# Second layer norm: scale and shift fused into one ScalarE pass, with the last row groups moved to GpSimd and the table store and transposes re-synchronised

A Trainium2 kernel in raw Bass, reviewed for correctness before it was run.

## The reference

~~~python
import numpy as np
import jax
import jax.numpy as jnp
def _softmax(x, axis=-1):
    return jax.nn.softmax(x, axis=axis)
def _gelu(x):
    return jax.nn.gelu(x, approximate=True)
def _silu(x):
    return jax.nn.silu(x)
def _sigmoid(x):
    return jax.nn.sigmoid(x)
def _layernorm(x, axis=-1, eps=1e-05):
    m = jnp.mean(x, axis=axis, keepdims=True)
    v = jnp.var(x, axis=axis, keepdims=True)
    return (x - m) / jnp.sqrt(v + eps)
def _scatter_add(tgt, idx, src, axis=0):
    return tgt.at[idx].add(src)
def _segment_sum(src, seg, n):
    return jax.ops.segment_sum(src, seg, n)
kernel_name = 'mk_gnn_preln_d2_gnn_r8_997d68'
def setup_inputs(seed: int=0):
    np.random.seed(seed)
    _w = jnp.asarray
    def _rec_inputs():
        import jax
        import jax.numpy as jnp
        _gk = jax.random.key(seed)
        x = -0.000202 + 1 * jax.random.normal(jax.random.fold_in(_gk, 1), (6250, 128), jnp.float32)
        src = jax.random.randint(jax.random.fold_in(_gk, 2), (100000,), 0, 6250, jnp.int32)
        dst = jnp.minimum((6250 * jax.random.uniform(jax.random.fold_in(_gk, 3), (100000,)) ** 2.0).astype(jnp.int32), 49999)
        _o = jnp.argsort(dst, stable=True)
        src = src[_o]
        dst = dst[_o]
        edge_attr_128 = 7.68618e-05 + 1.00005 * jax.random.normal(jax.random.fold_in(_gk, 11), (100000, 128), jnp.float32)
        return (x, src, dst, edge_attr_128)
    x, src, dst, edge_attr_128 = _rec_inputs()
    def _L0_gnn_setup():
        import jax, jax.numpy as jnp
        import numpy as np
        N_NODES = 6250
        BN_EPS = 1e-05
        def _gine_layer(x, src, dst, edge_attr, W1l, b1l, gl, bl, W2l, b2l):
            msg = jax.nn.relu(x[src] + edge_attr)
            agg = jax.ops.segment_sum(msg, dst, num_segments=N_NODES)
            h = (x + agg) @ W1l + b1l
            mu = jnp.mean(h, axis=0)
            var = jnp.mean(jnp.square(h - mu), axis=0)
            h = (h - mu) * jax.lax.rsqrt(var + BN_EPS) * gl + bl
            h = jax.nn.relu(h)
            h = jax.nn.relu(h @ W2l + b2l)
            return jax.nn.relu(h)
        key = jax.random.key(seed)
        ks = jax.random.split(key, 10)
        n, e, d, L = (N_NODES, 62500, 128, 2)
        x = jax.random.normal(ks[0], (n, d), dtype=jnp.float32)
        edge_index = jax.random.randint(ks[1], (2, e), 0, n, dtype=jnp.int64)
        edge_attr = jax.random.normal(ks[2], (e, d), dtype=jnp.float32)
        W1 = jax.random.normal(ks[3], (L, d, d), dtype=jnp.float32) * 0.05
        b1 = jax.random.normal(ks[4], (L, d), dtype=jnp.float32) * 0.02
        gamma = 1.0 + 0.1 * jax.random.normal(ks[5], (L, d), dtype=jnp.float32)
        beta = 0.1 * jax.random.normal(ks[6], (L, d), dtype=jnp.float32)
        W2 = jax.random.normal(ks[7], (L, d, d), dtype=jnp.float32) * 0.05
        b2 = jax.random.normal(ks[8], (L, d), dtype=jnp.float32) * 0.02
        return {'x': x, 'edge_index': edge_index, 'edge_attr': edge_attr, 'W1': W1, 'b1': b1, 'gamma': gamma, 'beta': beta, 'W2': W2, 'b2': b2}
    _L0_gnn_all = _L0_gnn_setup()
    _L0_gnn_in = {k: v for k, v in _L0_gnn_all.items() if k in ('W1', 'b1', 'gamma', 'beta', 'W2', 'b2')}
    del _L0_gnn_all
    def _L1_gnn_setup():
        import jax, jax.numpy as jnp
        import numpy as np
        N_NODES = 6250
        N_EDGES = 100000
        D = 128
        def _gin_conv(x, edge_index, wA, bA, wB, bB, eps):
            src, dst = (edge_index[0], edge_index[1])
            agg = jax.ops.segment_sum(x[src], dst, num_segments=x.shape[0])
            h = (1.0 + eps) * x + agg
            h = jax.nn.relu(h @ wA.T + bA) @ wB.T + bB
            return h
        key = jax.random.key(seed)
        ks = jax.random.split(key, 8)
        std = 1.0 / np.sqrt(D)
        inp = {'features': jax.random.normal(ks[0], (N_NODES, D), dtype=jnp.float32), 'edge_index': jax.random.randint(ks[1], (2, N_EDGES), 0, N_NODES, dtype=jnp.int64), 'w1a': jax.random.normal(ks[2], (D, D), dtype=jnp.float32) * std, 'b1a': jnp.zeros((D,), dtype=jnp.float32), 'w1b': jax.random.normal(ks[3], (D, D), dtype=jnp.float32) * std, 'b1b': jnp.zeros((D,), dtype=jnp.float32), 'eps1': jnp.float32(0.0), 'w2a': jax.random.normal(ks[4], (D, D), dtype=jnp.float32) * std, 'b2a': jnp.zeros((D,), dtype=jnp.float32), 'w2b': jax.random.normal(ks[5], (D, D), dtype=jnp.float32) * std, 'b2b': jnp.zeros((D,), dtype=jnp.float32), 'eps2': jnp.float32(0.0)}
        return inp
    _L1_gnn_all = _L1_gnn_setup()
    _L1_gnn_in = {k: v for k, v in _L1_gnn_all.items() if k in ('w1a', 'b1a', 'w1b', 'b1b', 'eps1', 'w2a', 'b2a', 'w2b', 'b2b', 'eps2')}
    del _L1_gnn_all
    return {'x': x, 'src': src, 'dst': dst, 'edge_attr_128': edge_attr_128, 'L0_gnn_W1': _L0_gnn_in['W1'], 'L0_gnn_b1': _L0_gnn_in['b1'], 'L0_gnn_gamma': _L0_gnn_in['gamma'], 'L0_gnn_beta': _L0_gnn_in['beta'], 'L0_gnn_W2': _L0_gnn_in['W2'], 'L0_gnn_b2': _L0_gnn_in['b2'], 'L1_gnn_w1a': _L1_gnn_in['w1a'], 'L1_gnn_b1a': _L1_gnn_in['b1a'], 'L1_gnn_w1b': _L1_gnn_in['w1b'], 'L1_gnn_b1b': _L1_gnn_in['b1b'], 'L1_gnn_eps1': _L1_gnn_in['eps1'], 'L1_gnn_w2a': _L1_gnn_in['w2a'], 'L1_gnn_b2a': _L1_gnn_in['b2a'], 'L1_gnn_w2b': _L1_gnn_in['w2b'], 'L1_gnn_b2b': _L1_gnn_in['b2b'], 'L1_gnn_eps2': _L1_gnn_in['eps2']}
def reference(x, src, dst, edge_attr_128, L0_gnn_W1, L0_gnn_b1, L0_gnn_gamma, L0_gnn_beta, L0_gnn_W2, L0_gnn_b2, L1_gnn_w1a, L1_gnn_b1a, L1_gnn_w1b, L1_gnn_b1b, L1_gnn_eps1, L1_gnn_w2a, L1_gnn_b2a, L1_gnn_w2b, L1_gnn_b2b, L1_gnn_eps2):
    import jax
    import jax.numpy as jnp
    def _L0_gnn_ref(x, edge_index, edge_attr, W1, b1, gamma, beta, W2, b2):
        import jax, jax.numpy as jnp
        import numpy as np
        N_NODES = 6250
        BN_EPS = 1e-05
        def _gine_layer(x, src, dst, edge_attr, W1l, b1l, gl, bl, W2l, b2l):
            msg = jax.nn.relu(x[src] + edge_attr)
            agg = jax.ops.segment_sum(msg, dst, num_segments=N_NODES)
            h = (x + agg) @ W1l + b1l
            mu = jnp.mean(h, axis=0)
            var = jnp.mean(jnp.square(h - mu), axis=0)
            h = (h - mu) * jax.lax.rsqrt(var + BN_EPS) * gl + bl
            h = jax.nn.relu(h)
            h = jax.nn.relu(h @ W2l + b2l)
            return jax.nn.relu(h)
        src, dst = (edge_index[0], edge_index[1])
        L = W1.shape[0]
        for l in range(L):
            x = _gine_layer(x, src, dst, edge_attr, W1[l], b1[l], gamma[l], beta[l], W2[l], b2[l])
        return x
    def _L1_gnn_ref(features, edge_index, w1a, b1a, w1b, b1b, eps1, w2a, b2a, w2b, b2b, eps2):
        import jax, jax.numpy as jnp
        import numpy as np
        N_NODES = 6250
        N_EDGES = 100000
        D = 128
        def _gin_conv(x, edge_index, wA, bA, wB, bB, eps):
            src, dst = (edge_index[0], edge_index[1])
            agg = jax.ops.segment_sum(x[src], dst, num_segments=x.shape[0])
            h = (1.0 + eps) * x + agg
            h = jax.nn.relu(h @ wA.T + bA) @ wB.T + bB
            return h
        x = jax.nn.relu(_gin_conv(features, edge_index, w1a, b1a, w1b, b1b, eps1))
        x = _gin_conv(x, edge_index, w2a, b2a, w2b, b2b, eps2)
        return x
    edge_index = jnp.stack([src, dst])
    h = jnp.maximum(_layernorm(x, axis=-1), 0.0)
    x = x + _L0_gnn_ref(h, edge_index, edge_attr_128, L0_gnn_W1, L0_gnn_b1, L0_gnn_gamma, L0_gnn_beta, L0_gnn_W2, L0_gnn_b2)
    h = jnp.maximum(_layernorm(x, axis=-1), 0.0)
    x = x + _L1_gnn_ref(h, edge_index, L1_gnn_w1a, L1_gnn_b1a, L1_gnn_w1b, L1_gnn_b1b, L1_gnn_eps1, L1_gnn_w2a, L1_gnn_b2a, L1_gnn_w2b, L1_gnn_b2b, L1_gnn_eps2)
    return x
_drawn_inputs = setup_inputs
def setup_inputs(seed=0):
    import zlib
    import numpy as np
    out = dict(_drawn_inputs(seed))
    spreads = {'L1_gnn_b1a': (0.0, 0.8),
     'L1_gnn_b1b': (0.0, 0.447),
     'L1_gnn_b2a': (0.0, 0.8),
     'L1_gnn_b2b': (0.0, 0.8)}
    factors = {'edge_attr_128': 8.0,
     'L0_gnn_b1': 8.0,
     'L0_gnn_gamma': 6.108,
     'L0_gnn_beta': 2.954,
     'L0_gnn_b2': 3.635}
    for name, (base, spread) in spreads.items():
        noise = np.random.default_rng([zlib.crc32(name.encode()), seed]).standard_normal(out[name].shape)
        drawn = base * np.exp(spread * noise) if base else spread * noise
        out[name] = jnp.asarray(drawn.astype(out[name].dtype))
    for name, factor in factors.items():
        out[name] = (out[name] * factor).astype(out[name].dtype)
    return out
~~~

## The kernel before

This version passed the check below.

Parts that the change does not touch are left out, as marked.

~~~python
from contextlib import ExitStack
from itertools import accumulate, groupby
from math import sqrt
import concourse.bass as bass
from concourse import mybir
ALU = mybir.AluOpType
ACT = mybir.ActivationFunctionType
AX_X = mybir.AxisListType.X
F32 = mybir.dt.float32
I32 = mybir.dt.int32
I16 = mybir.dt.int16
F16 = mybir.dt.float16
BF16 = mybir.dt.bfloat16
U8 = mybir.dt.uint8
P = 128
NODES = 6250
EDGES = 100000
D = 128
ROW_BYTES = 4 * D
EPP = 4
SUP = P * EPP
SUPERS = -(-EDGES // SUP)
TAIL_START = EDGES - SUP
OVERLAP = SUPERS * SUP - EDGES
SLOTS = 4
TURNS = SUPERS // SLOTS
HALVES = (range(0, 2), range(2, SLOTS))
WINDOWS = len(HALVES)
PAIRED = SUPERS // 2
WIN = 160
BLOCKS = -(-NODES // P)
PADDED = BLOCKS * P
ACC = PADDED + WIN
GB = 4
GROUPS = -(-BLOCKS // GB)
FIRST = P
SECOND = SUPERS - FIRST
LAST_BLOCK = NODES - (BLOCKS - 1) * P
SKIP = 34
COUNTED = SKIP * SLOTS
CHUNKS = COUNTED * EPP
CW = 38
HALF = P // 2
HALVES_OF = 2 * CHUNKS
CB = BLOCKS * CW
CBANKS = -(-CB // 512)
IOTA = (CB // 2 + 3) // 4 * 4
CELL_PARTS = ((0, IOTA), (IOTA, CB))
# ... lines 49 to 63 left out
UNIT_SIZES = unit_sizes()
UNITS = len(UNIT_SIZES)
UNIT_END = list(accumulate(UNIT_SIZES))
UNIT_OF = [k for k, n in enumerate(UNIT_SIZES) for _ in range(n)]
PIECES = [[(0, P)] if UNIT_OF[2 * c] == UNIT_OF[2 * c + 1] else [(0, HALF), (HALF, P)] for c in range(CHUNKS)]
USED_AFTER = list(accumulate(map(len, PIECES)))
UNIT_USED = [USED_AFTER[(e - 1) // 2] - e % 2 for e in UNIT_END]
UNIT_RUNS = []
# ... lines 72 to 74 left out
KEPT_TURNS = TURNS - SKIP
LEFT_PAIRS = KEPT_TURNS // 2
UPG = 12
KEPT = (LEFT_PAIRS + 1) * UPG
RING = 3
XG = 3
CELL_RING = 6
EDGE_TURNS = 2 * TURNS
RAW_TURNS = 2
ROW_SLOT = 2
ROW_TURNS = (26, TURNS - 1)
ROW_START = 3
BY_SYNC = 6
ACT_GROUPS = ((0, 0), (0, 0))
BY_ACT = sum(map(sum, ACT_GROUPS))
ROW_STEP = BY_SYNC + BY_ACT
ROW_LOAD = 4
RAW_CHUNKS = SLOTS * EPP
LAYER_UNITS = [min((k for k in range(UNITS) if UNIT_END[k] % 2 == 0), key=lambda k: abs(UNIT_END[k] - CHUNKS)) + 1, UNITS]
LAYER_CHUNKS = [0] + [UNIT_END[k - 1] // 2 for k in LAYER_UNITS]
COUNT_TURNS = TURNS - 1 - RAW_TURNS
# ... lines 96 to 131 left out
MOST_CHUNKS = max(len(turn_chunks(n)) for n in range(EDGE_TURNS))
MOST_HOTS = max(len(turn_chunks(n)) + len(parted(turn_chunks(n))) for n in range(EDGE_TURNS))
SPLIT = [(0, 13), (13, 25), (25, 37), (37, BLOCKS)]
HALF_B = SPLIT[1][1]
PARTS = 3
LN_EPS = 1e-5
BN_EPS = 1e-5
LAYERS = 4
# ... lines 140 to 143 left out
assert CBANKS == 4 and UPG * CW <= 512 and HALF_B * UPG >= CELL_RING * BLOCKS // 2
def group_blocks(g):
    return range(g * GB, min((g + 1) * GB, BLOCKS))
def group_cols(g):
# ... lines 148 to 151 left out
def gnn_kernel(nc, x, src, dst, edge_attr, W1, b1, gamma, beta, W2, b2,
               w1a, b1a, w1b, b1b, eps1, w2a, b2a, w2b, b2b, eps2, out):
    with ExitStack() as ctx:
        ctx.enter_context(nc.allow_non_contiguous_dma(reason="columns of biases"))
        def sb(name, shape, dt=F32):
            return ctx.enter_context(nc.sbuf_tensor(name, shape, dt))
        def sem(name):
            return ctx.enter_context(nc.semaphore(name))
        count_store = nc.dram_tensor("count_store", [KEPT, P, CB], F16, kind="Internal").ap()
        table = nc.dram_tensor("node_table", [PADDED, D], F32, kind="Internal").ap()
# ... lines 162 to 202 left out
        cell_shift_f = chunk_f
        plan_f = sb("plan_f", [1, 4])
        plan_i = sb("plan_i", [1, 4], I32)
        use_counts = sb("use_counts", [P, 1])
        fit_max = sb("fit_max", [P, 1])
        cell_all = sb("cell_all", [P, CHUNKS])
        src_lo_all = sb("src_lo_all", [P, CHUNKS])
        rows_x = sb("rows_x", [P, BLOCKS, D])
        rows_h = sb("rows_h", [P, BLOCKS, D])
        acc = sb("acc", [P, ACC])
        hid_rows = hid[:, :].rearrange("p (b d) -> p b d", d=D)
        ln_tmp = sb("ln_tmp", [P, 3, BLOCKS])
        ln_neg_mean = sb("ln_neg_mean", [P, BLOCKS])
        ln_var = sb("ln_var", [P, BLOCKS])
        ln_rstd = sb("ln_rstd", [P, BLOCKS])
        bn_stats = sb("bn_stats", [P, GROUPS, 6])
        bn_mv = sb("bn_mv", [P, 2])
        bn_std = sb("bn_std", [P, 1])
        bn_scale = sb("bn_scale", [P, 1])
        bn_shift = sb("bn_shift", [P, 1])
        bn_tmp = sb("bn_tmp", [P, 1])
        idx = sb("idx", [P, 2, SLOTS, EPP], I32)
        xg = sb("xg", [P, XG, SLOTS, EPP, D])
        first_i = sb("first_i", [1, 2, WINDOWS], I32)
        hot = hid[:, 0:2 * SLOTS * EPP * WIN].rearrange("p (q u j w) -> p q u j w", q=2, u=SLOTS, j=EPP)
        late_hot = rows_h[:, :, :].rearrange("p b d -> p (b d)")[:, 0:2 * SLOTS * EPP * WIN].rearrange(
            "p (q c w) -> p q c w", q=2, w=WIN)
        cell_room = sb("cell_room", [P, max(UPG * HALF_B * CW, CELL_RING * CB)], F16)
        last_hot = cell_room[:, 0:2 * SLOTS * EPP * WIN].bitcast(F32).rearrange("p (u j w) -> p u j w", u=SLOTS, j=EPP)
        cells = cell_room[:, 0:CELL_RING * CB].rearrange("p (r c) -> p r c", c=CB)
        counts = [cell_room[:, 0:UPG * HALF_B * CW].rearrange("p (s c) -> p s c", s=UPG),
# ... lines 234 to 247 left out
        psG = ctx.enter_context(nc.psum_tensor("psG", [P, 4, 512], F32))
        psA = ctx.enter_context(nc.psum_tensor("psA", [P, 4, 512], F32))
# ... lines 250 to 270 left out
        flag_turned = sem("flag_turned")
        shift_turned = sem("shift_turned")
        flag_ready = sem("flag_ready")
        chunks_turned = sem("chunks_turned")
        cell_shift_ready = sem("cell_shift_ready")
        cell_shift_turned = sem("cell_shift_turned")
        rounds_ready = sem("rounds_ready")
        more_consts = sem("more_consts")
        plan_ready = sem("plan_ready")
        fit_step = sem("fit_step")
        fit_turned = sem("fit_turned")
        vec = sem("vec")
        ln_var_ready = sem("ln_var_ready")
        ln_std_ready = sem("ln_std_ready")
        centred = sem("centred")
        bias_added = sem("bias_added")
        rows_ready = sem("rows_ready")
        table_written = sem("table_written")
        cols_turned = sem("cols_turned")
        cols_ready = sem("cols_ready")
        first_done = sem("first_done")
        hid_ready = sem("hid_ready")
        bn_var_ready = sem("bn_var_ready")
        bn_std_ready = sem("bn_std_ready")
        bn_ready = sem("bn_ready")
        act_ready = sem("act_ready")
        second_done = sem("second_done")
        next_ready = sem("next_ready")
        rows_turned = sem("rows_turned")
        acc_scaled = sem("acc_scaled")
        resid_ready = sem("resid_ready")
# ... lines 302 to 330 left out
        cells_ready = sem("cells_ready")
        cells_used = sem("cells_used")
        count_evicted = sem("count_evicted")
        count_stored = [sem(f"count_stored{h}") for h in range(2)]
        idx_ready = [sem(f"idx_ready{q}") for q in range(2)]
        row_gathered = [[sem(f"row_gathered{q}_{h}") for h in range(WINDOWS)] for q in range(2)]
        counts_loaded = [sem(f"counts_loaded{h}") for h in range(2)]
        reduced = [sem(f"reduced{q}") for q in range(2)]
        added = sem("added")
        counts_used = [sem(f"counts_used{h}") for h in range(2)]
        products_out = sem("products_out")
        hot_ready = [sem(f"hot_ready{q}") for q in range(2)]
        table_b = table.rearrange("(b p) d -> p b d", p=P)
        LG = GROUPS
        PARAMS = 16 * (2 * 6 + 4 + 3 + 1 + 2)
        CENTRED = (GROUPS - 4, GROUPS)
        LAG = 2
        NSPLIT = len(SPLIT)
        CHUNK_ROWS = ((0, FIRST), (1, COUNTED - FIRST))
        STAT_COLS = ((0, 0, 0, 3, 2, 0), (1, 0, 3, 1, 0, 256), (2, 1, 0, 1, 1, 256), (3, 1, 1, 3, 3, 0))
        CHUNK_COLS = (((0, 0), (3, 400)), ((2, 0), (3, 432)))
        def load_rounds(eng):
            eng.wait_ge(rounds_ready, 1)
            return eng.value_load(plan_i[0:1, 0:1], min_val=1, max_val=BLOCKS)
        def load_plan(eng):
            eng.wait_ge(plan_ready, 2)
            return (eng.value_load(plan_i[0:1, 1:2], min_val=0, max_val=SKIP),
                    eng.value_load(plan_i[0:1, 2:3], min_val=LEFT_PAIRS, max_val=TURNS // 2),
                    eng.value_load(plan_i[0:1, 3:4], min_val=0, max_val=1))
        def attributes_of(n):
            e0 = n % TURNS * SLOTS * SUP
# ... lines 362 to 382 left out
        def _(sp):
# ... lines 384 to 392 left out
            for g in range(GROUPS):
                b0, nb = g * GB, len(group_blocks(g))
                if g < GROUPS - 1:
                    sp.dma_start(rows_x[:, b0:b0 + nb, :],
                                 x[b0 * P:(b0 + nb) * P, :].rearrange("(b p) d -> p b d", p=P)).then_inc(x_loaded[g], 16)
                else:
                    sp.dma_start(rows_x[0:LAST_BLOCK, b0, :], x[b0 * P:NODES, :]).then_inc(x_loaded[g], 16)
            load_indices(dst, 2, dst_loaded)
            for l in range(2):
# ... lines 402 to 422 left out
            def gather_rows(layer, t):
                for k, p, groups in row_runs(row_work(t)[0:BY_SYNC], ROW_LOAD):
                    if p < ROW_STEP:
                        sp.wait_ge(table_written, 16 * GROUPS * (layer + 1))
                        sp.wait_ge(summed, buffer_free(layer, k))
                    _, rows = nc.values_load_multi_w_load_instructions(
                        row_list(k, p, groups), [mybir.EngineType.SP], min_val=0, max_val=(NODES - 1) * ROW_BYTES,
                        skip_runtime_bounds_check_because="the load checks its address against the table itself")
                    for i, row in enumerate(rows):
                        r, j = p + i // EPP, i % EPP
                        sp.dma_start(row_slots[row_buffer(layer, k)][r:r + 1, j * D:(j + 1) * D].bitcast(U8),
                                     row_bytes(row)).then_inc(row_landed[k], 16)
            def store_table(version):
                for g in range(GROUPS):
                    b0, nb = g * GB, len(group_blocks(g))
                    sp.wait_ge(rows_ready, version * LG + g + 1)
                    sp.dma_start(table_b[:, b0:b0 + nb, :], rows_h[:, b0:b0 + nb, :]).then_inc(table_written, 16)
            def edges(layer):
                for n in range(layer * TURNS, (layer + 1) * TURNS):
                    for k in units_in(turn_chunks(n)):
                        sp.wait_ge(count_evicted, k + 1)
                        sp.dma_start(count_store[k], count_out[:, k % 2, :]).then_inc(count_stored[k % 2], 16)
                    gather_rows(layer, n % TURNS)
            def load_half(layer, k, h):
                group = 0 if isinstance(k, int) else sp.snap(k * use).with_bounds(min_val=0, max_val=LEFT_PAIRS)
                n = sp.snap(k + groups_before(layer, pairs) + 1)
                b = (slice(0, HALF_B * CW), slice(HALF_B * CW, CB))[h]
                sp.wait_ge(counts_used[h], n)
                sp.dma_start(counts[h][:, :, :],
                             count_store[bass.DynSlice(group * UPG, UPG), :, b].rearrange("s p c -> p s c")
                             ).then_inc(counts_loaded[h], 16)
# ... lines 454 to 479 left out
            for g in range(GROUPS):
                b0, nb = g * GB, len(group_blocks(g))
                sp.wait_ge(rows_ready, LAYERS * LG + g + 1)
                if g < GROUPS - 1:
                    sp.dma_start(out[b0 * P:(b0 + nb) * P, :].rearrange("(b p) d -> p b d", p=P),
                                 rows_h[:, b0:b0 + nb, :]).then_inc(out_written, 16)
                else:
                    sp.dma_start(out[b0 * P:NODES, :], rows_h[0:LAST_BLOCK, b0, :]).then_inc(out_written, 16)
            sp.wait_ge(out_written, 16 * GROUPS)
        @block.gpsimd
        def _(pool):
            nc.gpsimd.memset(rows_x[:, BLOCKS - 1, :], 0.0).then_inc(pad_cleared, 1)
            nc.gpsimd.memset(acc[:, PADDED:ACC], 0.0).then_inc(consts_made, 1)
            nc.gpsimd.memset(small_eps[:, :], LN_EPS).then_inc(consts_made, 1)
            nc.gpsimd.memset(ident[:, :], 0.0).then_inc(consts_made, 1)
            pool.wait_ge(consts_made, 3)
            nc.gpsimd.affine_select(out=ident[:, :], in_=ident[:, :], compare_op=ALU.not_equal, fill=1.0,
                                    base=0, pattern=[[-1, P]], channel_multiplier=1).then_inc(consts_made, 1)
            nc.gpsimd.iota(iota_c[:, :], pattern=[[1, IOTA]], base=0, channel_multiplier=0).then_inc(more_consts, 1)
            nc.gpsimd.iota(round_off[:, :], pattern=[[WIN, BLOCKS + 1]], base=0, channel_multiplier=0,
                           allow_small_or_imprecise_dtypes=True).then_inc(more_consts, 1)
            nc.gpsimd.memset(ones_row[:, :], 1.0).then_inc(more_consts, 1)
            nc.gpsimd.memset(half_rows[:, 0, 0:HALF], 1.0).then_inc(more_consts, 1)
            nc.gpsimd.memset(half_rows[:, 0, HALF:P], 0.0).then_inc(more_consts, 1)
            nc.gpsimd.memset(half_rows[:, 1, 0:HALF], 0.0).then_inc(more_consts, 1)
            nc.gpsimd.memset(half_rows[:, 1, HALF:P], 1.0).then_inc(more_consts, 1)
            pool.wait_ge(src_ready, 2)
            for layer in range(2):
                if layer == 1:
                    pool.wait_ge(table_written, 16 * GROUPS * 2)
                for n in range(layer * TURNS, (layer + 1) * TURNS):
                    if n == RAW_TURNS:
                        pool.wait_ge(table_written, 16 * GROUPS)
                    for u in range(SLOTS):
                        if by_rows(n, u):
                            continue
                        h = u // len(HALVES[0])
                        if n >= XG and u == min(v for v in HALVES[h] if not by_rows(n, v)):
                            pool.wait_ge(summed, (n - XG) * SLOTS + HALVES[h][-1] + 1)
                        for j in range(EPP):
                            s = (n % TURNS) * SLOTS + u
                            nc.gpsimd.indirect_dma_start(
                                xg[:, n % XG, u, j, :], None, x if n < RAW_TURNS else table,
                                bass.IndirectOffsetOnAxis(ap=src_all[:, s, j:j + 1], axis=0),
                            ).then_inc(gathered[n % XG][u], 16)
            rounds = load_rounds(pool)
            skipped, pairs, use = load_plan(pool)
            for layer in range(2, LAYERS):
                pool.wait_ge(table_written, 16 * GROUPS * (layer + 1))
                def turn(k, q):
                    m = pool.snap(k + uses_before(layer, q, pairs))
                    pool.wait_ge(idx_ready[q], pool.snap(k + groups_before(layer, pairs) + 1))
                    pool.wait_ge(reduced[q], pool.snap(m * rounds + 1))
                    pool.sem_inc(slots_opened, 1)
                    for u in range(SLOTS):
                        for j in range(EPP):
                            nc.gpsimd.indirect_dma_start(
                                xg[:, q, u, j, :], None, table,
                                bass.IndirectOffsetOnAxis(ap=idx[:, q, u, j:j + 1], axis=0),
                            ).then_inc(row_gathered[q][u // len(HALVES[0])], 16)
                with pool.Fori(0, pairs) as k:
                    turn(k, 0)
                    turn(k, 1)
                turn(pairs, 0)
        @block.scalar
        def _(act):
            act.sem_inc(products_out, 1)
            for half in range(2):
                rows = (FIRST, SECOND)[half]
                act.wait_ge(src_turned, half + 1)
                act.copy(src_all[:, half * FIRST:half * FIRST + rows, :].rearrange("p s j -> p j s"),
                         psG[:, half, :].rearrange("p (j s) -> p j s", j=EPP)[:, :, 0:rows]).then_inc(src_ready, 1)
            def norm_rows(q, version):
                act.wait_ge(ln_var_ready, q + 1)
                act.activation(ln_rstd[:, :], ln_var[:, :], ACT.Sqrt, bias=small_eps[:, 0:1]).then_inc(ln_std_ready, 1)
                if version > 0:
                    act.wait_ge(table_written, 16 * LG * version)
                for g in range(CENTRED[q]):
                    for b in group_blocks(g):
                        last = act.activation(rows_h[:, b, :], rows_x[:, b, :], ACT.Relu, bias=ln_neg_mean[:, b:b + 1])
                    last.then_inc(centred, 1)
            def centre_raw(n):
                act.wait_ge(raw_var_ready, n + 1)
                act.activation(raw_rstd, raw_var, ACT.Sqrt, bias=small_eps[:, 0:1]).then_inc(raw_std_ready, 1)
                for u in range(SLOTS):
                    for j in range(EPP):
                        c = u * EPP + j
                        last = act.activation(xg[:, n, u, j, :], xg[:, n, u, j, :], ACT.Relu, bias=raw_neg_mean[:, c:c + 1])
                    last.then_inc(raw_centred, 1)
            def units_out(chunks):
                for k in units_in(chunks):
                    act.wait_ge(cells_used, UNIT_USED[k])
                    if k >= 2:
                        act.wait_ge(count_stored[k % 2], 16 * (k // 2))
                    act.copy(count_out[:, k % 2, :], psA[:, :, :].rearrange("p k c -> p (k c)")[:, 0:CB]
                             ).then_inc(count_evicted, 1)
# ... lines 576 to 606 left out
            def messages(n, slots):
                half = ea[:, n % RING, slots[0]:slots[-1] + 1, :, :].rearrange("p u j d -> p (u j d)")
                act.activation(half, half, ACT.Relu).then_inc(msg_ready, 1)
            def edges(layer):
                start = RAW_TURNS if layer == 0 else layer * TURNS
# ... lines 612 to 660 left out
            def split_features(layer):
                for c in range(NSPLIT + 1):
                    if c < NSPLIT:
                        a, b = SPLIT[c]
                        act.wait_ge(rows_ready, (layer + 1) * LG)
                        act.activation(xp[:, a:b, 0, :], rows_h[:, a:b, :], ACT.Copy,
                                       scale=use_counts[:, 0:1]).then_inc(hi_ready, 1)
                    if c > 0:
                        a, b = SPLIT[c - 1]
                        act.wait_ge(rest_ready, (layer - 2) * NSPLIT + c)
                        act.copy(xp[:, a:b, 1, :], hid_rows[:, a:b, :]).then_inc(mid_ready, 1)
            def hidden(layer, g):
# ... lines 673 to 675 left out
                act.activation(hid[:, c0:c0 + w], psG[:, bank, 0:w], ACT.Identity if layer < 2 else ACT.Relu,
                               bias=bias_first[:, layer:layer + 1]).then_inc(hid_ready, 1)
            def second_out(layer, g):
                c0, w = group_cols(g)
                act.wait_ge(second_done, layer * LG + g + 1)
                act.activation(acc[:, c0:c0 + w], psA[:, g % 4, 0:w], ACT.Relu,
                               bias=bias_second[:, layer:layer + 1]).then_inc(next_ready, 1)
            def rows_out(layer, g):
                b0, nb = g * GB, len(group_blocks(g))
                if g == 0:
                    act.wait_ge(table_written, 16 * LG * (1, None, 3)[layer])
                act.wait_ge(rows_turned, layer * LG + g + 1)
                bank = g % 4 if layer != 2 else 2 + g % 2
                act.copy(rows_h[:, b0:b0 + nb, :], psG[:, bank, 0:nb * P].rearrange("p (b d) -> p b d", d=D)
                         ).then_inc(rows_ready, 1)
            def mlp(layer):
                if layer < 2:
                    for g in range(GROUPS):
                        hidden(layer, g)
                    act.wait_ge(bn_var_ready, layer + 1)
                    act.activation(bn_std[:, :], bn_mv[:, 1:2], ACT.Sqrt, bias=small_eps[:, 0:1]).then_inc(bn_std_ready, 1)
                    act.wait_ge(bn_ready, layer + 1)
                    act.wait_ge(hid_ready, (layer + 1) * LG)
                behind = (LAG + 2, LAG - 1, 2 * LAG + 1, 0)[layer]
                for g in range(GROUPS + behind):
                    if g < GROUPS and layer < 2:
                        c0, w = group_cols(g)
                        act.activation(hid[:, c0:c0 + w], hid[:, c0:c0 + w], ACT.Relu, bias=bn_shift[:, 0:1],
                                       scale=bn_scale[:, 0:1]).then_inc(act_ready, 1)
                    elif g < GROUPS:
                        hidden(layer, g)
# ... lines 707 to 735 left out
        def _(dve):
            steps = [0]
            def link(ins):
                steps[0] += 1
                ins.then_inc(vec, 1)
# ... lines 741 to 746 left out
            def stats_of(g):
                for b in group_blocks(g):
                    last = nc.vector.bn_stats(ln_stats[:, b, :], rows_x[:, b, :])
                return last
            def norm_rows(q):
                mean = lambda k: ln_stats[:, :, 3 * k + 1]
                sq = lambda k: ln_stats[:, :, 3 * k + 2]
                nc.vector.tensor_tensor(ln_tmp[:, 0, :], mean(0), mean(1), ALU.add)
                nc.vector.tensor_tensor(ln_tmp[:, 1, :], mean(0), mean(1), ALU.subtract)
                link(nc.vector.tensor_tensor(ln_tmp[:, 2, :], sq(0), sq(1), ALU.add))
                nc.vector.tensor_scalar(ln_neg_mean[:, :], ln_tmp[:, 0, :], -0.5, None, ALU.mult)
                link(nc.vector.scalar_tensor_tensor(out=ln_var[:, :], in0=ln_tmp[:, 1, :], scalar=0.25,
                                                    in1=ln_tmp[:, 1, :], op0=ALU.mult, op1=ALU.mult))
                nc.vector.scalar_tensor_tensor(out=ln_var[:, :], in0=ln_tmp[:, 2, :], scalar=1.0 / D,
                                               in1=ln_var[:, :], op0=ALU.mult, op1=ALU.add).then_inc(ln_var_ready, 1)
                for g in range(CENTRED[q], GROUPS):
                    for b in group_blocks(g):
                        last = nc.vector.tensor_scalar(rows_h[:, b, :], rows_x[:, b, :], ln_neg_mean[:, b:b + 1], 0.0,
                                                       ALU.add, ALU.max)
                    if g == GROUPS - 1:
                        link(last)
                dve.wait_ge(ln_std_ready, q + 1)
                link(nc.vector.reciprocal(ln_rstd[:, :], ln_rstd[:, :]))
                for g in range(GROUPS + LAG):
                    if g < GROUPS:
                        b0, nb = g * GB, len(group_blocks(g))
                        if g < CENTRED[q]:
                            dve.wait_ge(centred, q * CENTRED[0] + g + 1)
                        nc.vector.tensor_tensor(rows_h[:, b0:b0 + nb, :], rows_h[:, b0:b0 + nb, :],
                                                ln_rstd[:, b0:b0 + nb].unsqueeze(2).broadcast_to((P, nb, D)),
                                                ALU.mult).then_inc(rows_ready, 1)
                    if q == 1 and g >= LAG:
                        c0, w = group_cols(g - LAG)
                        dve.wait_ge(cols_turned, LG + g - LAG + 1)
                        nc.vector.tensor_scalar(acc[:, c0:c0 + w], psG[:, (g - LAG) % 4, 0:w], one_eps[:, 0:1], None,
                                                ALU.mult).then_inc(cols_ready, 1)
            def raw_statistics(n):
                for u in range(SLOTS):
                    dve.wait_ge(gathered[n][u], 16 * EPP)
                for u in range(SLOTS):
                    for j in range(EPP):
                        last = nc.vector.bn_stats(raw_stats[:, u * EPP + j, :], xg[:, n, u, j, :])
                link(last)
# ... lines 790 to 797 left out
                nc.vector.scalar_tensor_tensor(out=raw_var, in0=raw_tmp[:, 2, :], scalar=1.0 / D,
                                               in1=raw_var, op0=ALU.mult, op1=ALU.add).then_inc(raw_var_ready, 1)
            def raw_sums(n):
                dve.wait_ge(raw_std_ready, n + 1)
# ... lines 802 to 819 left out
            def clear_windows(layer):
                if layer == 0:
                    dve.wait_ge(weights_ready, 4)
                dve.wait_ge(rows_ready, (layer + 1) * LG)
                nc.vector.memset(psG[:, 0:2, :], 0.0).then_inc(windows_cleared, 1)
                nc.vector.memset(first_i[:, :, :], 0).then_inc(windows_cleared, 1)
# ... lines 826 to 841 left out
            def set_windows(n, r, rows, iota):
                q, super0 = n % 2, (n % TURNS) * SLOTS
                pair0 = super0 // 2
                nc.vector.tensor_scalar(first_i[:, q, :], pair_f[:, pair0:pair0 + WINDOWS],
                                        round_off[0:1, bass.DynSlice(r, 1)], float(NODES),
                                        ALU.add, ALU.min).then_inc(firsts_set[q], 1)
                loc = loc_all[:, super0:super0 + SLOTS, :].rearrange("p s j -> p (s j)")
                nc.vector.scalar_tensor_tensor(
# ... lines 850 to 885 left out
            def slot_sum(n, u):
# ... lines 887 to 894 left out
                nc.vector.tensor_tensor(ea[:, n % RING, u, :, :].rearrange("p j d -> p (j d)"), ea_stage, rows,
                                        ALU.add).then_inc(summed, 1)
            def choose_plan():
                dve.wait_ge(fit_turned, 1)
                nc.vector.tensor_reduce(plan_f[:, 2:3], psA[0:1, 3, 0:P], AX_X, ALU.max).then_inc(fit_step, 1)
                dve.wait_ge(fit_step, 3)
                nc.vector.tensor_scalar(plan_f[:, 3:4], plan_f[:, 2:3], float(CW), None, ALU.is_lt).then_inc(flag_ready, 1)
                dve.wait_ge(flag_ready, 1)
                nc.vector.tensor_copy(plan_i[:, 3:4], plan_f[:, 3:4])
                nc.vector.tensor_scalar(plan_i[:, 1:2], plan_f[:, 3:4], float(SKIP), None, ALU.mult).then_inc(plan_ready, 1)
                nc.vector.tensor_scalar(plan_i[:, 2:3], plan_f[:, 3:4], -float(SKIP // 2), float(TURNS // 2), ALU.mult,
                                        ALU.add).then_inc(plan_ready, 1)
            def edges(layer):
                clear_windows(layer)
# ... lines 909 to 1004 left out
            def mlp(layer):
# ... lines 1006 to 1042 left out
                else:
                    behind = LAG + 1
                    for g in range(GROUPS + (behind if layer == 2 else 0)):
# ... lines 1046 to 1051 left out
                        if layer == 2 and g >= behind:
                            c0, w = group_cols(g - behind)
                            dve.wait_ge(rows_turned, layer * LG + g - behind + 1)
                            nc.vector.tensor_scalar(acc[:, c0:c0 + w], acc[:, c0:c0 + w], one_eps[:, 1:2], None,
                                                    ALU.mult).then_inc(acc_scaled, 1)
            dve.wait_ge(pad_cleared, 1)
            for g in range(GROUPS):
# ... lines 1059 to 1063 left out
            for h, rows in halves:
# ... lines 1065 to 1072 left out
                nc.vector.tensor_tensor(st[:, 2:3], st[:, 1:2], st[:, 0:1], ALU.subtract).then_inc(stat_ready, 1)
                nc.vector.tensor_scalar(f, f, st[:, 0:1], None, ALU.subtract).then_inc(loc_float, 1)
            raw_statistics(0)
            for h, rows in halves:
# ... lines 1077 to 1123 left out
            dve.wait_ge(src_cells, 2)
            nc.vector.tensor_scalar(src_hi, src_c, P.bit_length() - 1, None, ALU.arith_shift_right).then_inc(src_cells, 1)
            nc.vector.tensor_scalar(src_c, src_c, P - 1, None, ALU.bitwise_and).then_inc(src_cells, 1)
            dve.wait_ge(src_cells, 4)
            nc.vector.tensor_copy(src_lo_all[:, :].rearrange("p (s j) -> p s j", j=EPP), src_c)
            for h, rows in CHUNK_ROWS:
                bank, at = CHUNK_COLS[1][h]
                part = slice(h * FIRST, h * FIRST + rows)
                nc.vector.scalar_tensor_tensor(
                    out=cell_all[:, :].rearrange("p (s j) -> p j s", j=EPP)[:, :, part],
                    in0=src_hi.rearrange("p s j -> p j s")[:, :, part], scalar=float(CW),
                    in1=psG[:, bank, at:at + EPP * rows].rearrange("p (j s) -> p j s", j=EPP),
                    op0=ALU.mult, op1=ALU.add).then_inc(src_cells, 1)
            dve.wait_ge(src_cells, 6)
            dve.wait_ge(cell_shift_turned, 2)
            for bank in range(2):
                part = slice(bank * 512, min(CHUNKS, (bank + 1) * 512))
                nc.vector.tensor_tensor(cell_all[:, part], cell_all[:, part], psA[:, bank, 0:part.stop - part.start],
                                        ALU.add).then_inc(src_cells, 1)
            dve.wait_ge(src_cells, 8)
            nc.vector.scalar_tensor_tensor(out=edge_cell, in0=src_hi.rearrange("p s j -> p (s j)"), scalar=-float(CW),
                                           in1=cell_all[:, :], op0=ALU.mult, op1=ALU.add).then_inc(fit_step, 1)
            dve.wait_ge(fit_step, 1)
            nc.vector.tensor_reduce(fit_max[:, :], edge_cell, AX_X, ALU.max).then_inc(fit_step, 1)
            dve.wait_ge(shift_turned, 1)
            link(nc.vector.tensor_tensor(loc_all[:, :, :], loc_all[:, :, :],
# ... lines 1150 to 1182 left out
        def _(pe):
            for q in range(2):
                pe.sem_inc(scattered[q], 1)
                pe.sem_inc(reduced[q], 1)
            for h in range(2):
                pe.sem_inc(counts_used[h], 1)
            pe.wait_ge(consts_made, 4)
            def turn_indices(tables, ready, bank0, done):
                for h, rows in ((0, FIRST), (1, SECOND)):
                    pe.wait_ge(ready, h + 1)
                    for j in range(EPP):
                        last = nc.tensor.transpose(psG[:, bank0 + h, j * P:j * P + rows],
                                                   flt[0:rows, tables + h, j::EPP], ident[0:rows, 0:rows])
                    last.then_inc(done, 1)
            turn_indices(0, src_float, 0, src_turned)
            pe.wait_ge(src_ready, 2)
            def turn_rows(q):
                for g in range(GROUPS):
                    pe.wait_ge(rows_ready, (0, 2)[q] * LG + g + 1)
                    if g >= 4:
                        pe.wait_ge(cols_ready, q * LG + g - 3)
                    for k, b in enumerate(group_blocks(g)):
                        last = nc.tensor.transpose(psG[:, g % 4, k * P:(k + 1) * P], rows_h[:, b, :], ident[:, :])
                    last.then_inc(cols_turned, 1)
            def build_counts(n):
                chunks = turn_chunks(n)
                for i, c in enumerate(chunks):
                    if i == 0:
                        pe.wait_ge(src_hot_ready, hots(n))
                    for p0, p1 in PIECES[c]:
                        k = UNIT_OF[2 * c + p0 // HALF]
                        first = 2 * c + p0 // HALF == UNIT_END[k] - UNIT_SIZES[k]
                        end = 2 * c + p1 // HALF == UNIT_END[k]
                        if first and k > 0:
# ... lines 1217 to 1319 left out
            def second_product(layer, g):
                c0, w = group_cols(g)
                pe.wait_ge(act_ready if layer < 2 else hid_ready, layer * LG + g + 1)
                if g >= 4:
                    pe.wait_ge(next_ready, layer * LG + g - 3)
                nc.tensor.matmul(psA[:, g % 4, 0:w], w_second[:, layer, :], hid[:, c0:c0 + w],
                                 start=True, stop=True).then_inc(second_done, 1)
            def last_product(layer, g):
                pe.wait_ge(hid_ready, layer * LG + g + 1)
                if g >= 4:
                    pe.wait_ge(rows_ready, LAYERS * LG + g - 3)
                for k, b in enumerate(group_blocks(g)):
                    last = nc.tensor.matmul(psA[:, g % 4, k * P:(k + 1) * P], hid[:, b * P:(b + 1) * P],
                                            w_second[:, layer, :], start=True, stop=True)
                last.then_inc(second_done, 1)
            def to_rows(layer, g, bank, banks):
                pe.wait_ge(next_ready, layer * LG + g + 1)
                if g >= banks:
                    pe.wait_ge(resid_ready if layer == 1 else rows_ready, {0: 1, 1: 0, 2: 3}[layer] * LG + g - banks + 1)
                else:
                    pe.wait_ge(hid_ready, (layer + 1) * LG if layer < 2 else layer * LG + g + 1)
                for k, b in enumerate(group_blocks(g)):
                    last = nc.tensor.transpose(psG[:, bank, k * P:(k + 1) * P], acc[:, b * P:(b + 1) * P], ident[:, :])
# ... lines 1343 to 1398 left out
_INS = ['x', 'src', 'dst', 'edge_attr_128', 'L0_gnn_W1', 'L0_gnn_b1', 'L0_gnn_gamma', 'L0_gnn_beta', 'L0_gnn_W2',
        'L0_gnn_b2', 'L1_gnn_w1a', 'L1_gnn_b1a', 'L1_gnn_w1b', 'L1_gnn_b1b', 'L1_gnn_eps1', 'L1_gnn_w2a',
        'L1_gnn_b2a', 'L1_gnn_w2b', 'L1_gnn_b2b', 'L1_gnn_eps2']
def kernel(**inputs):
# ... lines 1403 to 1408 left out
    for name in _INS:
        a = _np.ascontiguousarray(_np.atleast_1d(_np.asarray(inputs[name])))
        arrays[f"in_{name}_dram"] = a
        args.append(nc.dram_tensor(f"in_{name}_dram", a.shape, _mybir.dt.from_np(a.dtype), kind="ExternalInput").ap())
    out = nc.dram_tensor("out_dram", (NODES, D), F32, kind="ExternalOutput").ap()
# ... lines 1414 to 1417 left out
~~~

## The change

The second layer norm used to centre every row group on ScalarE and then scale it on VectorE. The change has VectorE compute `ln_shift = -mean * rstd` once, so that ScalarE can produce `relu(x * rstd + shift)` in a single activation for groups 0 to 8. GpSimd, idle at that point, normalises groups 9 to 12 in two steps. The table store and the transposes wait on `rows_normed` for GpSimd's groups, and ScalarE brings `rows_ready` up to its usual 13 per version.

~~~diff
--- before.py
+++ after.py
@@ -214,8 +214,9 @@
         ln_tmp = sb("ln_tmp", [P, 3, BLOCKS])
         ln_neg_mean = sb("ln_neg_mean", [P, BLOCKS])
         ln_var = sb("ln_var", [P, BLOCKS])
         ln_rstd = sb("ln_rstd", [P, BLOCKS])
+        ln_shift = sb("ln_shift", [P, BLOCKS])
         bn_stats = sb("bn_stats", [P, GROUPS, 6])
         bn_mv = sb("bn_mv", [P, 2])
         bn_std = sb("bn_std", [P, 1])
         bn_scale = sb("bn_scale", [P, 1])
@@ -282,8 +283,11 @@
         vec = sem("vec")
         ln_var_ready = sem("ln_var_ready")
         ln_std_ready = sem("ln_std_ready")
         centred = sem("centred")
+        ln_ready = sem("ln_ready")
+        rows_shifted = sem("rows_shifted")
+        rows_normed = sem("rows_normed")
         bias_added = sem("bias_added")
         rows_ready = sem("rows_ready")
         table_written = sem("table_written")
         cols_turned = sem("cols_turned")
@@ -342,9 +346,10 @@
         hot_ready = [sem(f"hot_ready{q}") for q in range(2)]
         table_b = table.rearrange("(b p) d -> p b d", p=P)
         LG = GROUPS
         PARAMS = 16 * (2 * 6 + 4 + 3 + 1 + 2)
-        CENTRED = (GROUPS - 4, GROUPS)
+        CENTRED = GROUPS - 4
+        BY_ACT_ROWS = GROUPS - 4
         LAG = 2
         NSPLIT = len(SPLIT)
         CHUNK_ROWS = ((0, FIRST), (1, COUNTED - FIRST))
         STAT_COLS = ((0, 0, 0, 3, 2, 0), (1, 0, 3, 1, 0, 256), (2, 1, 0, 1, 1, 256), (3, 1, 1, 3, 3, 0))
@@ -434,9 +439,12 @@
                                      row_bytes(row)).then_inc(row_landed[k], 16)
             def store_table(version):
                 for g in range(GROUPS):
                     b0, nb = g * GB, len(group_blocks(g))
-                    sp.wait_ge(rows_ready, version * LG + g + 1)
+                    if version == 2 and g >= BY_ACT_ROWS:
+                        sp.wait_ge(rows_normed, g - BY_ACT_ROWS + 1)
+                    else:
+                        sp.wait_ge(rows_ready, version * LG + g + 1)
                     sp.dma_start(table_b[:, b0:b0 + nb, :], rows_h[:, b0:b0 + nb, :]).then_inc(table_written, 16)
             def edges(layer):
                 for n in range(layer * TURNS, (layer + 1) * TURNS):
                     for k in units_in(turn_chunks(n)):
@@ -521,8 +529,18 @@
                             nc.gpsimd.indirect_dma_start(
                                 xg[:, n % XG, u, j, :], None, x if n < RAW_TURNS else table,
                                 bass.IndirectOffsetOnAxis(ap=src_all[:, s, j:j + 1], axis=0),
                             ).then_inc(gathered[n % XG][u], 16)
+            pool.wait_ge(ln_ready, 1)
+            for g in range(BY_ACT_ROWS, GROUPS):
+                b0, nb = g * GB, len(group_blocks(g))
+                for b in group_blocks(g):
+                    last = nc.gpsimd.tensor_scalar(rows_h[:, b, :], rows_x[:, b, :], ln_rstd[:, b:b + 1], ln_shift[:, b:b + 1],
+                                                   ALU.mult, ALU.add)
+                last.then_inc(rows_shifted, 1)
+                pool.wait_ge(rows_shifted, g - BY_ACT_ROWS + 1)
+                nc.gpsimd.tensor_scalar(rows_h[:, b0:b0 + nb, :], rows_h[:, b0:b0 + nb, :], 0.0, None, ALU.max
+                                        ).then_inc(rows_normed, 1)
             rounds = load_rounds(pool)
             skipped, pairs, use = load_plan(pool)
             for layer in range(2, LAYERS):
                 pool.wait_ge(table_written, 16 * GROUPS * (layer + 1))
@@ -553,12 +571,22 @@
                 act.wait_ge(ln_var_ready, q + 1)
                 act.activation(ln_rstd[:, :], ln_var[:, :], ACT.Sqrt, bias=small_eps[:, 0:1]).then_inc(ln_std_ready, 1)
                 if version > 0:
                     act.wait_ge(table_written, 16 * LG * version)
-                for g in range(CENTRED[q]):
-                    for b in group_blocks(g):
-                        last = act.activation(rows_h[:, b, :], rows_x[:, b, :], ACT.Relu, bias=ln_neg_mean[:, b:b + 1])
-                    last.then_inc(centred, 1)
+                if q == 0:
+                    for g in range(CENTRED):
+                        for b in group_blocks(g):
+                            last = act.activation(rows_h[:, b, :], rows_x[:, b, :], ACT.Relu, bias=ln_neg_mean[:, b:b + 1])
+                        last.then_inc(centred, 1)
+                else:
+                    act.wait_ge(ln_ready, 1)
+                    for g in range(BY_ACT_ROWS):
+                        for b in group_blocks(g):
+                            last = act.activation(rows_h[:, b, :], rows_x[:, b, :], ACT.Relu, bias=ln_shift[:, b:b + 1],
+                                                  scale=ln_rstd[:, b:b + 1])
+                        last.then_inc(rows_ready, 1)
+                    act.wait_ge(rows_normed, GROUPS - BY_ACT_ROWS)
+                    act.sem_inc(rows_ready, GROUPS - BY_ACT_ROWS)
             def centre_raw(n):
                 act.wait_ge(raw_var_ready, n + 1)
                 act.activation(raw_rstd, raw_var, ACT.Sqrt, bias=small_eps[:, 0:1]).then_inc(raw_std_ready, 1)
                 for u in range(SLOTS):
@@ -758,21 +786,24 @@
                 link(nc.vector.scalar_tensor_tensor(out=ln_var[:, :], in0=ln_tmp[:, 1, :], scalar=0.25,
                                                     in1=ln_tmp[:, 1, :], op0=ALU.mult, op1=ALU.mult))
                 nc.vector.scalar_tensor_tensor(out=ln_var[:, :], in0=ln_tmp[:, 2, :], scalar=1.0 / D,
                                                in1=ln_var[:, :], op0=ALU.mult, op1=ALU.add).then_inc(ln_var_ready, 1)
-                for g in range(CENTRED[q], GROUPS):
-                    for b in group_blocks(g):
-                        last = nc.vector.tensor_scalar(rows_h[:, b, :], rows_x[:, b, :], ln_neg_mean[:, b:b + 1], 0.0,
-                                                       ALU.add, ALU.max)
-                    if g == GROUPS - 1:
-                        link(last)
+                if q == 0:
+                    for g in range(CENTRED, GROUPS):
+                        for b in group_blocks(g):
+                            last = nc.vector.tensor_scalar(rows_h[:, b, :], rows_x[:, b, :], ln_neg_mean[:, b:b + 1], 0.0,
+                                                           ALU.add, ALU.max)
+                        if g == GROUPS - 1:
+                            link(last)
                 dve.wait_ge(ln_std_ready, q + 1)
                 link(nc.vector.reciprocal(ln_rstd[:, :], ln_rstd[:, :]))
+                if q == 1:
+                    nc.vector.tensor_tensor(ln_shift[:, :], ln_neg_mean[:, :], ln_rstd[:, :], ALU.mult).then_inc(ln_ready, 1)
                 for g in range(GROUPS + LAG):
-                    if g < GROUPS:
+                    if q == 0 and g < GROUPS:
                         b0, nb = g * GB, len(group_blocks(g))
-                        if g < CENTRED[q]:
-                            dve.wait_ge(centred, q * CENTRED[0] + g + 1)
+                        if g < CENTRED:
+                            dve.wait_ge(centred, g + 1)
                         nc.vector.tensor_tensor(rows_h[:, b0:b0 + nb, :], rows_h[:, b0:b0 + nb, :],
                                                 ln_rstd[:, b0:b0 + nb].unsqueeze(2).broadcast_to((P, nb, D)),
                                                 ALU.mult).then_inc(rows_ready, 1)
                     if q == 1 and g >= LAG:
@@ -1197,9 +1228,12 @@
             turn_indices(0, src_float, 0, src_turned)
             pe.wait_ge(src_ready, 2)
             def turn_rows(q):
                 for g in range(GROUPS):
-                    pe.wait_ge(rows_ready, (0, 2)[q] * LG + g + 1)
+                    if q == 1 and g >= BY_ACT_ROWS:
+                        pe.wait_ge(rows_normed, g - BY_ACT_ROWS + 1)
+                    else:
+                        pe.wait_ge(rows_ready, (0, 2)[q] * LG + g + 1)
                     if g >= 4:
                         pe.wait_ge(cols_ready, q * LG + g - 3)
                     for k, b in enumerate(group_blocks(g)):
                         last = nc.tensor.transpose(psG[:, g % 4, k * P:(k + 1) * P], rows_h[:, b, :], ident[:, :])
~~~

## The check

The check is the build for the chip, then a run in the instruction-level simulator with its race detector on. The run must end, and the outputs must be finite and agree with the reference within bounds. The ways it can end:

A. it passes
B. a data race: two accesses to the same memory (SBUF, PSUM or DRAM) that nothing orders, a PSUM bank conflict among them
C. a semaphore race: a wait that different increments can meet, or an increment or clear that is not ordered with a wait and can change what the wait sees
D. deadlock or hang: instructions wait on each other for ever, whether the build finds the cycle, the simulator stops, or the run times out
E. NaN or inf turns up in an output or on the way
F. wrong values: finite, but they differ from the reference by more than the check allows
G. a read of memory that was never written or still holds another tile's data, or an access out of bounds
H. the build refuses the kernel: no space, an operand or instruction that the hardware rules do not allow, or a check of the builder such as low-precision accumulation
I. the chip stops the program with an error

## The review, before the run

Sizes: `BLOCKS` = 49 and `GROUPS` = 13. `BY_ACT_ROWS` = 9, so ScalarE takes blocks 0–35 and GpSimd takes blocks 36–48. Version 2 moves `rows_ready` from 26 to 39.

**`rows_ready`, the least trusted place.** ScalarE issues nine group activations ending in `last.then_inc(rows_ready, 1)`. It then runs `act.wait_ge(rows_normed, GROUPS - BY_ACT_ROWS)` and `act.sem_inc(rows_ready, GROUPS - BY_ACT_ROWS)`.
- The first nine increments fire when an activation completes. The `sem_inc` stands alone. The Trainium skill's PSUM page says semaphore ops run on the sequencer, which waits only for dispatch of earlier engine instructions, so a standalone increment is no completion signal.
- The only wait before it is on GpSimd's semaphore. Nothing like `act.wait_ge(rows_ready, 2 * LG + 9)` makes ScalarE's own groups finish first.
- GpSimd has 13 short block ops plus four clamps, and ScalarE has 36 activations. `rows_normed` may well be 4 already when the last activation is dispatched.
- With eight groups complete the value is 34. The +4 makes it 38 while group 8 is in flight.
- SP's `sp.wait_ge(rows_ready, version * LG + g + 1)` and PE's `pe.wait_ge(rows_ready, (0, 2)[q] * LG + g + 1)` ask for 35 at g = 8. Either the ninth activation or the `sem_inc` can meet that wait. With the skill's 8-deep ScalarE queue, g = 7 and even g = 6 are exposed too.
- An early pass would store or transpose a block of `rows_h` still being written.
- The existing kernel does wait on its own engine's completions, for example `act.wait_ge(hid_ready, (layer + 1) * LG)`. Program order is therefore not taken as completion.
- The visible older `sem_inc` calls are safe: they prime a semaphore at the start or, as with `slots_opened`, raise one that nothing waits on.
- The total of 39 is right, so `split_features` at `(layer + 1) * LG` sees everything complete.

**`ln_rstd`, `ln_shift`: safe.** The reciprocal goes through `link` before the multiply that raises `ln_ready`. ScalarE and GpSimd both wait for `ln_ready`. `ln_neg_mean` precedes a linked instruction.

**`rows_x`: safe.** VectorE's statistics, and so the residual before them, precede `ln_ready`. VectorE no longer waits on `centred` here, but it waits on `cols_turned` for all 13 groups, which follows the readers through PE. This inherits the weak `rows_ready` wait for group 8.

**`rows_h`: safe on the GpSimd side.** GpSimd passed `pool.wait_ge(table_written, 16 * GROUPS * 2)` in layer 1, so the previous store has finished reading. `late_hot` overlaps blocks 36–39, but its use starts only in layer 2, behind VectorE's wait for the third table version. GpSimd's in-place clamp waits on `rows_shifted`, which counts 1 to 4. SP and PE wait on `rows_normed` 1 to 4 for g = 9 to 12.

**Deadlock: none found.** GpSimd normalises after its layer 0 and 1 gathers and before waiting for the third table version. `ln_ready` needs only VectorE and ScalarE's `ln_std_ready`. PE and VectorE still alternate through `cols_turned` and `cols_ready`.

**`centred`: safe.** It is now used only for q = 0, nine increments against waits of 1 to 9.

**Numerics: safe.** `rstd` is positive, so `relu(x - m) * r` equals `relu(x * r - m * r)` up to rounding.

**Build.** GpSimd touches SBUF only, with fp32 operands and fp32 pointer scalars. `ln_shift` adds 196 bytes per partition to a crowded SBUF, a small risk. Three more semaphores should fit.

Chances: A 0.35, B 0.07, C 0.48, D 0.02, E 0.01, F 0.02, G 0.01, H 0.03, I 0.01.

Forecast: C.

## The result

The version failed with a semaphore race.

~~~text
SemaphoreRace: Activation (I-14287) increments semaphore 150:rows_ready from 35 to 39 and is not ordered after SP (I-6726)'s wait for it >= 27, which can be met by Activation (I-14253) (incremented it to 27) and also by this update: on hardware the wait may pass after either.
~~~

## The repair

A later version passed the same check. Against the failing version:

~~~diff
--- before.py
+++ after.py
@@ -578,20 +578,22 @@
                             last = act.activation(rows_h[:, b, :], rows_x[:, b, :], ACT.Relu, bias=ln_neg_mean[:, b:b + 1])
                         last.then_inc(centred, 1)
                 else:
                     act.wait_ge(ln_ready, 1)
                     for g in range(BY_ACT_ROWS):
                         for b in group_blocks(g):
                             last = act.activation(rows_h[:, b, :], rows_x[:, b, :], ACT.Relu, bias=ln_shift[:, b:b + 1],
                                                   scale=ln_rstd[:, b:b + 1])
                         last.then_inc(rows_ready, 1)
-                    act.wait_ge(rows_normed, GROUPS - BY_ACT_ROWS)
-                    act.sem_inc(rows_ready, GROUPS - BY_ACT_ROWS)
+                    act.wait_ge(rows_ready, 2 * LG + BY_ACT_ROWS)
+                    for g in range(BY_ACT_ROWS, GROUPS):
+                        act.wait_ge(rows_normed, g - BY_ACT_ROWS + 1)
+                        act.sem_inc(rows_ready, 1)
             def centre_raw(n):
                 act.wait_ge(raw_var_ready, n + 1)
                 act.activation(raw_rstd, raw_var, ACT.Sqrt, bias=small_eps[:, 0:1]).then_inc(raw_std_ready, 1)
                 for u in range(SLOTS):
                     for j in range(EPP):
                         c = u * EPP + j
                         last = act.activation(xg[:, n, u, j, :], xg[:, n, u, j, :], ACT.Relu, bias=raw_neg_mean[:, c:c + 1])
                     last.then_inc(raw_centred, 1)
             def units_out(chunks):
~~~

## Why

**Lines at fault.** In `norm_rows(1, …)` ScalarE issues nine groups of activations, each group ending in `last.then_inc(rows_ready, 1)`. Two standalone lines follow:

`act.wait_ge(rows_normed, GROUPS - BY_ACT_ROWS)`
`act.sem_inc(rows_ready, GROUPS - BY_ACT_ROWS)`

An increment attached to an activation fires when that activation completes. The only wait between those activations and the `sem_inc` is for GpSimd's `rows_normed`. GpSimd starts from the same `ln_ready` as ScalarE and needs nothing from ScalarE's nine groups. No line therefore orders the +4 after those nine increments, although it stands behind them in program order.

**Arithmetic of the message.** `GROUPS` = 13 and `BY_ACT_ROWS` = 9. Versions 0 and 1 leave `rows_ready` at 26. The nine groups take it to 35, and the +4 takes it to 39, which is the step the tool names for I-14287. SP's wait for 27 fits `version * LG + g + 1` with version 2 and g = 0. The activation that raised the semaphore to 27 is the last one of group 0.

In the simulated run the values came in the intended order, 27 up to 35 and then 39. The detector asks whether anything forces that order. From 26, the +4 alone would give 30, so the wait for 27 could pass with no group written. The +4 is also not ordered after SP's wait. Two different increments can meet the wait, hence `SemaphoreRace`.

By the same reading, SP's waits for 28 to 35 and PE's waits in `turn_rows(1)` for 27 to 35 are exposed too. With j groups complete the +4 gives 30 + j. The message lists only the one pair.

**What repairs it.** `act.wait_ge(rows_ready, 2 * LG + BY_ACT_ROWS)` waits for 35. At that point only the nine activations can have raised the semaphore above 26, since ScalarE's own later increments come behind this wait. Every remaining increment then follows the completion of all nine groups, so a wait for 27 to 35 can be met only by the activation meant for it. This is a cure: it removes the early pass itself.

**The rest of the repair.** The loop replaces one +4 by four +1 steps, each behind `act.wait_ge(rows_normed, g - BY_ACT_ROWS + 1)`. Each value from 36 to 39 then means that one more GpSimd group is done. Among the lines shown, `store_table(2)` and `turn_rows(1)` take groups 9 to 12 from `rows_normed`. `split_features` asks for the whole 39. No shown reader needs 36, 37 or 38. The self-wait with the original +4 kept would be the smallest repair by this reading (not run). The loop without the self-wait would still let a +1 meet the wait for 27 (not run).

The GpSimd arithmetic, `ln_shift`, the fused activation and the `centred` counts are unchanged by the repair.

**Not settled.** The evidence does not show whether the failing run's values were right, nor whether a left-out line waits for 36 to 38. It also does not show what the extra ScalarE wait costs.

## On a chip

It could do harm: the Trainium skill's PSUM page says semaphore ops run on the sequencer, which waits only for earlier engine instructions to be dispatched, so the +4 can land while the last activations are in flight, and SP or PE can then read unfinished `rows_h`. With the 8-deep ScalarE queue the skill gives, this would reach about the last groups before the `sem_inc` rather than group 0, and only if GpSimd finishes first. No chip run is shown.

## The review in hindsight

The forecast was right, and so was the cause. The deciding step was to separate the increments attached to activations from the standalone `sem_inc`, and then to ask what orders the two: "The only wait before it is on GpSimd's semaphore." The review also named the missing wait, `act.wait_ge(rows_ready, 2 * LG + 9)`, which is the value the repair waits for.

One estimate was narrower than what the detector checks. The review bounded the exposure by the queue depth: "g = 7 and even g = 6 are exposed too." That is a fair estimate of harm on hardware, but the detector does not use queue depth. It asks only for an ordering, so it reported the very first wait of the version, for 27. Adding 4 to the starting 26 gives 30, which already covers g = 0 to 3 with no activation complete.

The chance of 0.35 left on a pass was high, since no line had been found that ordered the two increments.

## What to carry to other kernels

When an engine both increments a semaphore on completing its own instructions and tops it up with a standalone `sem_inc`, check that it first waits for its own completions. Program order on one engine does not order the two. When a producer's work is split between engines behind one counter, take the starting value, and each value the earlier increments reach, add the later increment, and see which waits it could meet early; for each of them, look for what forces the earlier increments, or the wait itself, to come before the later increment.
